# Rework of the `touched` stage: static loops, grouped LayerNorm scale computation, matmul straight from `sT`, wider PSUM rotation

A Trainium2 kernel in raw Bass, reviewed for correctness before it was run.

## The reference

~~~python
import numpy as np
import jax
import jax.numpy as jnp
def _softmax(x, axis=-1):
    return jax.nn.softmax(x, axis=axis)
def _gelu(x):
    return jax.nn.gelu(x, approximate=True)
def _silu(x):
    return jax.nn.silu(x)
def _sigmoid(x):
    return jax.nn.sigmoid(x)
def _layernorm(x, axis=-1, eps=1e-05):
    m = jnp.mean(x, axis=axis, keepdims=True)
    v = jnp.var(x, axis=axis, keepdims=True)
    return (x - m) / jnp.sqrt(v + eps)
def _scatter_add(tgt, idx, src, axis=0):
    return tgt.at[idx].add(src)
def _segment_sum(src, seg, n):
    return jax.ops.segment_sum(src, seg, n)
kernel_name = 'mk_gnn_resnorm_d2_gnn_r64_334504'
def setup_inputs(seed: int=0):
    np.random.seed(seed)
    _w = jnp.asarray
    def _rec_inputs():
        import jax
        import jax.numpy as jnp
        _gk = jax.random.key(seed)
        x = -0.0002117 + 1 * jax.random.normal(jax.random.fold_in(_gk, 1), (10000, 512), jnp.float32)
        src = jax.random.randint(jax.random.fold_in(_gk, 2), (5000,), 0, 10000, jnp.int32)
        dst = jax.random.randint(jax.random.fold_in(_gk, 3), (5000,), 0, 10000, jnp.int32)
        _o = jnp.argsort(dst, stable=True)
        src = src[_o]
        dst = dst[_o]
        edge_attr_20 = jax.random.uniform(jax.random.fold_in(_gk, 12), (5000, 20), jnp.float32, 0.0, 0.999999)
        edge_attr_3 = -0.0005747 + 0.998114 * jax.random.normal(jax.random.fold_in(_gk, 13), (5000, 3), jnp.float32)
        edge_weight = jax.random.uniform(jax.random.fold_in(_gk, 15), (5000,), jnp.float32, 0.0, 0.999973)
        return (x, src, dst, edge_attr_20, edge_attr_3, edge_weight)
    x, src, dst, edge_attr_20, edge_attr_3, edge_weight = _rec_inputs()
    def _L0_gnn_setup():
        import jax, jax.numpy as jnp
        import numpy as np
        BN_EPS = 1e-05
        N_NODES, N_EDGES, D, N_LAYERS = (50000, 6250, 512, 3)
        key = jax.random.key(seed)
        k_x, k_e, k_w = jax.random.split(key, 3)
        x = jax.random.normal(k_x, (N_NODES, D), dtype=jnp.float32)
        edge_index = jax.random.randint(k_e, (2, N_EDGES), 0, N_NODES, dtype=jnp.int64)
        W = jax.random.normal(k_w, (N_LAYERS, D, D), dtype=jnp.float32) * (1.0 / np.sqrt(D))
        b = jnp.zeros((N_LAYERS, D), dtype=jnp.float32)
        gamma = jnp.ones((N_LAYERS, D), dtype=jnp.float32)
        beta = jnp.zeros((N_LAYERS, D), dtype=jnp.float32)
        return {'x': x, 'edge_index': edge_index, 'W': W, 'b': b, 'gamma': gamma, 'beta': beta}
    _L0_gnn_all = _L0_gnn_setup()
    _L0_gnn_in = {k: v for k, v in _L0_gnn_all.items() if k in ('W', 'b', 'gamma', 'beta')}
    del _L0_gnn_all
    def _L1_gnn_setup():
        import jax, jax.numpy as jnp
        import numpy as np
        N_ATOMS = 5000
        N_EDGES = 50000
        C = 128
        F = 128
        N_RBF = 20
        LOG2 = float(np.log(2.0))
        Y0 = float(1.0 / np.sqrt(4.0 * np.pi))
        Y1_SCALE = float(np.sqrt(3.0 / (4.0 * np.pi)))
        def shifted_softplus(x):
            return jax.nn.softplus(x) - LOG2
        def _forward(x, idx_i, idx_j, f_ij, rcut_ij, r_ij, W_in2f_s, W_in2f_v, Wf1, bf1, Wf2, bf2, W1_s, W1_v, W2_s, W2_v):
            n = x.shape[0]
            e = r_ij.shape[0]
            xs = x[:, :C] @ (W_in2f_s / np.sqrt(C))
            xv = jnp.einsum('nci,cf->nfi', x[:, C:].reshape(n, C, 3), W_in2f_v) / np.sqrt(C)
            sj = xs[idx_j]
            vj = xv[idx_j]
            u = r_ij / jnp.linalg.norm(r_ij, axis=-1, keepdims=True)
            Yv = Y1_SCALE * u
            o0a = sj * Y0
            o0b = jnp.einsum('efi,ei->ef', vj, Yv) / np.sqrt(3.0)
            s2 = jnp.stack([o0a, o0b], axis=-1).reshape(e, 2 * F)
            ova = sj[:, :, None] * Yv[:, None, :]
            ovb = vj * Y0
            v2 = jnp.stack([ova, ovb], axis=2)
            w1 = jnp.cross(vj, Yv[:, None, :]) / np.sqrt(2.0)
            ax, ay, az = (vj[..., 0], vj[..., 1], vj[..., 2])
            bx, by, bz = (Yv[:, None, 0], Yv[:, None, 1], Yv[:, None, 2])
            t = jnp.stack([(ax * by + ay * bx) / np.sqrt(2.0), (ay * bz + az * by) / np.sqrt(2.0), (2.0 * az * bz - ax * bx - ay * by) / np.sqrt(6.0), (az * bx + ax * bz) / np.sqrt(2.0), (ax * bx - ay * by) / np.sqrt(2.0)], axis=-1)
            h = shifted_softplus(f_ij @ Wf1 + bf1)
            W = (h @ Wf2 + bf2) * rcut_ij[:, None]
            m_s = s2 * W[:, :2 * F]
            m_v = (v2.reshape(e, 2 * F, 3) * W[:, 2 * F:4 * F, None]).reshape(e, 6 * F)
            m_w = (w1 * W[:, 4 * F:5 * F, None]).reshape(e, 3 * F)
            m_t = (t * W[:, 5 * F:6 * F, None]).reshape(e, 5 * F)
            x_ij = jnp.concatenate([m_s, m_v, m_w, m_t], axis=1)
            agg = jax.ops.segment_sum(x_ij, idx_i, num_segments=n)
            S = agg[:, :2 * F] @ (W1_s / np.sqrt(2 * F))
            V = jnp.einsum('nmi,mc->nci', agg[:, 2 * F:8 * F].reshape(n, 2 * F, 3), W1_v) / np.sqrt(2 * F)
            S = shifted_softplus(S)
            S = S @ (W2_s / np.sqrt(C))
            V = jnp.einsum('nci,cd->ndi', V, W2_v) / np.sqrt(C)
            return jnp.concatenate([S, V.reshape(n, 3 * C)], axis=1)
        key = jax.random.key(seed)
        ks = jax.random.split(key, 16)
        f32 = jnp.float32
        x = jax.random.normal(ks[0], (N_ATOMS, 4 * C), f32)
        idx_i = jnp.sort(jax.random.randint(ks[1], (N_EDGES,), 0, N_ATOMS))
        idx_j = jax.random.randint(ks[2], (N_EDGES,), 0, N_ATOMS)
        f_ij = jax.random.uniform(ks[3], (N_EDGES, N_RBF), f32)
        rcut_ij = jax.random.uniform(ks[4], (N_EDGES,), f32)
        r_ij = jax.random.normal(ks[5], (N_EDGES, 3), f32)
        W_in2f_s = jax.random.normal(ks[6], (C, F), f32)
        W_in2f_v = jax.random.normal(ks[7], (C, F), f32)
        Wf1 = jax.random.normal(ks[8], (N_RBF, F), f32) / np.sqrt(N_RBF)
        bf1 = 0.1 * jax.random.normal(ks[9], (F,), f32)
        Wf2 = jax.random.normal(ks[10], (F, 6 * F), f32) / np.sqrt(F)
        bf2 = 0.1 * jax.random.normal(ks[11], (6 * F,), f32)
        W1_s = jax.random.normal(ks[12], (2 * F, C), f32)
        W1_v = jax.random.normal(ks[13], (2 * F, C), f32)
        W2_s = jax.random.normal(ks[14], (C, C), f32)
        W2_v = jax.random.normal(ks[15], (C, C), f32)
        return dict(x=x, idx_i=idx_i, idx_j=idx_j, f_ij=f_ij, rcut_ij=rcut_ij, r_ij=r_ij, W_in2f_s=W_in2f_s, W_in2f_v=W_in2f_v, Wf1=Wf1, bf1=bf1, Wf2=Wf2, bf2=bf2, W1_s=W1_s, W1_v=W1_v, W2_s=W2_s, W2_v=W2_v)
    _L1_gnn_all = _L1_gnn_setup()
    _L1_gnn_in = {k: v for k, v in _L1_gnn_all.items() if k in ('W_in2f_s', 'W_in2f_v', 'Wf1', 'bf1', 'Wf2', 'bf2', 'W1_s', 'W1_v', 'W2_s', 'W2_v')}
    del _L1_gnn_all
    return {'x': x, 'src': src, 'dst': dst, 'edge_attr_20': edge_attr_20, 'edge_attr_3': edge_attr_3, 'edge_weight': edge_weight, 'L0_gnn_W': _L0_gnn_in['W'], 'L0_gnn_b': _L0_gnn_in['b'], 'L0_gnn_gamma': _L0_gnn_in['gamma'], 'L0_gnn_beta': _L0_gnn_in['beta'], 'L1_gnn_W_in2f_s': _L1_gnn_in['W_in2f_s'], 'L1_gnn_W_in2f_v': _L1_gnn_in['W_in2f_v'], 'L1_gnn_Wf1': _L1_gnn_in['Wf1'], 'L1_gnn_bf1': _L1_gnn_in['bf1'], 'L1_gnn_Wf2': _L1_gnn_in['Wf2'], 'L1_gnn_bf2': _L1_gnn_in['bf2'], 'L1_gnn_W1_s': _L1_gnn_in['W1_s'], 'L1_gnn_W1_v': _L1_gnn_in['W1_v'], 'L1_gnn_W2_s': _L1_gnn_in['W2_s'], 'L1_gnn_W2_v': _L1_gnn_in['W2_v']}
def reference(x, src, dst, edge_attr_20, edge_attr_3, edge_weight, L0_gnn_W, L0_gnn_b, L0_gnn_gamma, L0_gnn_beta, L1_gnn_W_in2f_s, L1_gnn_W_in2f_v, L1_gnn_Wf1, L1_gnn_bf1, L1_gnn_Wf2, L1_gnn_bf2, L1_gnn_W1_s, L1_gnn_W1_v, L1_gnn_W2_s, L1_gnn_W2_v):
    import jax
    import jax.numpy as jnp
    def _L0_gnn_ref(x, W, b, gamma, beta, edge_index):
        import jax, jax.numpy as jnp
        import numpy as np
        BN_EPS = 1e-05
        N_NODES, N_EDGES, D, N_LAYERS = (50000, 6250, 512, 3)
        N = x.shape[0]
        loops = jnp.arange(N, dtype=edge_index.dtype)
        src = jnp.concatenate([edge_index[0], loops])
        dst = jnp.concatenate([edge_index[1], loops])
        deg = jax.ops.segment_sum(jnp.ones(src.shape, jnp.float32), dst, num_segments=N)
        dinv = jax.lax.rsqrt(deg)
        norm = dinv[src] * dinv[dst]
        for l in range(W.shape[0]):
            h = x @ W[l].T
            agg = jax.ops.segment_sum(h[src] * norm[:, None], dst, num_segments=N) + b[l]
            mean = jnp.mean(agg, axis=0)
            var = jnp.mean((agg - mean) ** 2, axis=0)
            xn = (agg - mean) * jax.lax.rsqrt(var + BN_EPS)
            x = jax.nn.relu(gamma[l] * xn + beta[l])
        return x
    def _L1_gnn_ref(x, idx_i, idx_j, f_ij, rcut_ij, r_ij, W_in2f_s, W_in2f_v, Wf1, bf1, Wf2, bf2, W1_s, W1_v, W2_s, W2_v):
        import jax, jax.numpy as jnp
        import numpy as np
        N_ATOMS = 5000
        N_EDGES = 50000
        C = 128
        F = 128
        N_RBF = 20
        LOG2 = float(np.log(2.0))
        Y0 = float(1.0 / np.sqrt(4.0 * np.pi))
        Y1_SCALE = float(np.sqrt(3.0 / (4.0 * np.pi)))
        def shifted_softplus(x):
            return jax.nn.softplus(x) - LOG2
        def _forward(x, idx_i, idx_j, f_ij, rcut_ij, r_ij, W_in2f_s, W_in2f_v, Wf1, bf1, Wf2, bf2, W1_s, W1_v, W2_s, W2_v):
            n = x.shape[0]
            e = r_ij.shape[0]
            xs = x[:, :C] @ (W_in2f_s / np.sqrt(C))
            xv = jnp.einsum('nci,cf->nfi', x[:, C:].reshape(n, C, 3), W_in2f_v) / np.sqrt(C)
            sj = xs[idx_j]
            vj = xv[idx_j]
            u = r_ij / jnp.linalg.norm(r_ij, axis=-1, keepdims=True)
            Yv = Y1_SCALE * u
            o0a = sj * Y0
            o0b = jnp.einsum('efi,ei->ef', vj, Yv) / np.sqrt(3.0)
            s2 = jnp.stack([o0a, o0b], axis=-1).reshape(e, 2 * F)
            ova = sj[:, :, None] * Yv[:, None, :]
            ovb = vj * Y0
            v2 = jnp.stack([ova, ovb], axis=2)
            w1 = jnp.cross(vj, Yv[:, None, :]) / np.sqrt(2.0)
            ax, ay, az = (vj[..., 0], vj[..., 1], vj[..., 2])
            bx, by, bz = (Yv[:, None, 0], Yv[:, None, 1], Yv[:, None, 2])
            t = jnp.stack([(ax * by + ay * bx) / np.sqrt(2.0), (ay * bz + az * by) / np.sqrt(2.0), (2.0 * az * bz - ax * bx - ay * by) / np.sqrt(6.0), (az * bx + ax * bz) / np.sqrt(2.0), (ax * bx - ay * by) / np.sqrt(2.0)], axis=-1)
            h = shifted_softplus(f_ij @ Wf1 + bf1)
            W = (h @ Wf2 + bf2) * rcut_ij[:, None]
            m_s = s2 * W[:, :2 * F]
            m_v = (v2.reshape(e, 2 * F, 3) * W[:, 2 * F:4 * F, None]).reshape(e, 6 * F)
            m_w = (w1 * W[:, 4 * F:5 * F, None]).reshape(e, 3 * F)
            m_t = (t * W[:, 5 * F:6 * F, None]).reshape(e, 5 * F)
            x_ij = jnp.concatenate([m_s, m_v, m_w, m_t], axis=1)
            agg = jax.ops.segment_sum(x_ij, idx_i, num_segments=n)
            S = agg[:, :2 * F] @ (W1_s / np.sqrt(2 * F))
            V = jnp.einsum('nmi,mc->nci', agg[:, 2 * F:8 * F].reshape(n, 2 * F, 3), W1_v) / np.sqrt(2 * F)
            S = shifted_softplus(S)
            S = S @ (W2_s / np.sqrt(C))
            V = jnp.einsum('nci,cd->ndi', V, W2_v) / np.sqrt(C)
            return jnp.concatenate([S, V.reshape(n, 3 * C)], axis=1)
        return _forward(x, idx_i, idx_j, f_ij, rcut_ij, r_ij, W_in2f_s, W_in2f_v, Wf1, bf1, Wf2, bf2, W1_s, W1_v, W2_s, W2_v)
    edge_index = jnp.stack([src, dst])
    x = _layernorm(x + _L0_gnn_ref(x, L0_gnn_W, L0_gnn_b, L0_gnn_gamma, L0_gnn_beta, edge_index), axis=-1)
    x = _layernorm(x + _L1_gnn_ref(x, src, dst, edge_attr_20, edge_weight, edge_attr_3, L1_gnn_W_in2f_s, L1_gnn_W_in2f_v, L1_gnn_Wf1, L1_gnn_bf1, L1_gnn_Wf2, L1_gnn_bf2, L1_gnn_W1_s, L1_gnn_W1_v, L1_gnn_W2_s, L1_gnn_W2_v), axis=-1)
    return x
_drawn_inputs = setup_inputs
def setup_inputs(seed=0):
    import zlib
    import numpy as np
    out = dict(_drawn_inputs(seed))
    spreads = {'L0_gnn_b': (0.0, 0.8), 'L0_gnn_gamma': (1.0, 0.2), 'L0_gnn_beta': (0.0, 0.1)}
    factors = {'edge_attr_20': 3.585,
     'edge_weight': 3.428,
     'L1_gnn_bf1': 8.0,
     'L1_gnn_bf2': 5.435,
     'L1_gnn_W1_s': 5.763,
     'L1_gnn_W2_s': 5.736}
    for name, (base, spread) in spreads.items():
        noise = np.random.default_rng([zlib.crc32(name.encode()), seed]).standard_normal(out[name].shape)
        drawn = base * np.exp(spread * noise) if base else spread * noise
        out[name] = jnp.asarray(drawn.astype(out[name].dtype))
    for name, factor in factors.items():
        out[name] = (out[name] * factor).astype(out[name].dtype)
    return out
~~~

## The kernel before

This version passed the check below.

Parts that the change does not touch are left out, as marked.

~~~python
from contextlib import ExitStack
import numpy as np
import concourse.bass as bass
from concourse import mybir
F32, F32R = mybir.dt.float32, mybir.dt.float32r
BF16, I32 = mybir.dt.bfloat16, mybir.dt.int32
ALU, ACT, AX = mybir.AluOpType, mybir.ActivationFunctionType, mybir.AxisListType
P = 128
BN_EPS = LN_EPS = 1e-5
LOG2 = float(np.log(2.0))
Y0 = float(1.0 / np.sqrt(4.0 * np.pi))
Y1_SCALE = float(np.sqrt(3.0 / (4.0 * np.pi)))
SKIP = 1 << 20
class Steps:
    def __init__(self, engine, sem, base=0):
        self.engine, self.sem, self.base, self.n = engine, sem, base, 0
    def link(self, instruction):
        instruction.then_inc(self.sem, 1)
        self.n += 1
        self.engine.wait_ge(self.sem, self.base + self.n)
class Machine:
    def __init__(self, nc, ctx, n_nodes, n_edges, d):
# ... lines 23 to 36 left out
    def sb(self, name, shape, dt=F32):
        return self.ctx.enter_context(self.nc.sbuf_tensor(name, shape, dt))
    def ps(self, name, shape, dt=F32):
        return self.ctx.enter_context(self.nc.psum_tensor(name, shape, dt))
    def sem(self, name):
        self.counters.append(self.nc.alloc_semaphore(name=name))
        return self.counters[-1]
    def dram(self, name, shape, dt=F32):
        return self.nc.dram_tensor(name, shape, dt).ap()
# ... lines 46 to 438 left out
def merge(m, k, layer, table, merged_dram, ready):
# ... lines 440 to 447 left out
    G = [a[:, c, :] for a in k.aggT for c in range(m.C)]
    O = [k.rows_out[r // 2][:, (r % 2) * D:(r % 2 + 1) * D] for r in range(4)]
# ... lines 450 to 534 left out
def dense(m, k, layer, table, out_table, merged_dram, scatter, ready, merging):
# ... lines 536 to 556 left out
    def sync(sp):
        def body(t):
# ... lines 559 to 566 left out
            if t.runs(-1):
                q = t.slot(-1, 2)
                sp.wait_ge(rows, 4 * (t.block(-1) + 1))
                sp.dma_start(at(dst, t.block(-1)), k.rows_out[q][:]).then_inc(put[q], 16)
        turns(sp, body, 0, NB, 4, (NB - 12) // 4, NB)
        for q in range(2):
            sp.wait_ge(put[q], 16 * (NB // 2))
    def gpsimd(pool):
        def shift(t):
# ... lines 576 to 580 left out
        def body(t):
# ... lines 582 to 591 left out
            if t.runs(4):
                nc.gpsimd.tensor_copy(n.idx[t.slot(4, 4)][:], n.row[:, bass.ds(4 * (b + 1), 4)]).then_inc(staged, 1)
            for j in range(4):
                pool.indirect_dma_start(k.Cb[q][:, quarter[j]], None, merged_dram,
                                        bass.IndirectOffsetOnAxis(ap=n.idx[t.slot(3, 4)][:, j:j + 1], axis=0),
                                        bounds_check=m.EPAD - 1, oob_is_err=False).then_inc(got[q], 16)
            if norm and not first:
                shift(t)
            if scatter is not None:
                scatter.pair(pool, t, 3)
        nc.gpsimd.tensor_copy(n.idx[0][:], n.row[:, 0:4]).then_inc(staged, 1)
        if scatter is not None:
            scatter.begin(m, pool)
# ... lines 605 to 607 left out
    def vector(dve):
        def body(t):
            if isinstance(t.group, int) and t.s == -2:
                merging.mend_rows(dve)
            for j in range(4):
# ... lines 613 to 619 left out
                if norm and t.runs(3):
                    r = t.slot(3, 4)
                    if j == 0:
                        dve.wait_ge(read[r], 16 * (t.round(3, 4) + 1))
                    nc.vector.tensor_tensor(k.R[r][:, quarter[j]], k.R[r][:, quarter[j]], k.scale[:],
                                            ALU.mult).then_inc(scaled, 1)
                if t.runs(2):
                    b, r, q = t.block(2), t.slot(2, 4), t.slot(2, 2)
                    if j == 0:
                        dve.wait_ge(got[q], 64 * (t.round(2, 2) + 1))
                    dve.wait_ge(weighted, 4 * b + j + 1)
                    nc.vector.scalar_tensor_tensor(k.R[r][:, quarter[j]], k.Cb[q][:, quarter[j]],
                                                   n.edge_w[:, bass.ds(4 * b + j, 1)], k.R[r][:, quarter[j]],
                                                   ALU.mult, ALU.add).then_inc(joined, 1)
                if t.runs(0):
# ... lines 635 to 637 left out
                    if isinstance(t.group, int) and b == NB - 1:
                        view = view.rearrange("p (j n) -> p j n", j=4)[:, :, 0:m.TP]
                    nc.vector.bn_stats(k.stat[:, j, bass.ds(6 * b, 6)], view).then_inc(counted, 1)
        run(dve, body)
        dve.wait_ge(counted, 4 * NB)
    def scalar(act):
        def body(t):
            for j in range(4):
# ... lines 646 to 651 left out
                if t.runs(2):
# ... lines 653 to 655 left out
                    else:
                        act.wait_ge(read[r], 16 * (t.round(2, 4) + 1))
                    nc.scalar.activation(k.R[r][:, quarter[j]], k.R[r][:, quarter[j]],
                                         ACT.Relu if norm else ACT.Copy,
                                         scale=n.self_w[:, bass.ds(4 * b + j, 1)]).then_inc(weighted, 1)
                if t.runs(0):
                    b, q = t.block(), t.slot(0, 2)
                    act.wait_ge(product, 4 * b + j + 1)
                    ge(act, back, 4 * (b - 1))
                    ge(act, counted, 4 * (b - 1))
                    nc.scalar.copy(k.aggT[q][:, j, :], k.ps_b[j % 2][:]).then_inc(copied, 1)
                if t.runs(-1):
                    b, q = t.block(-1), t.slot(-1, 2)
# ... lines 669 to 672 left out
                    ge(act, put[q], 16 * t.round(-1, 2))
                    nc.scalar.copy(k.rows_out[q][:, quarter[j]], k.ps_c[j % 2][:]).then_inc(rows, 1)
        run(act, body)
    def tensor(pe):
# ... lines 677 to 756 left out
@stage
def finish_gcn(m, k, n_layers, table, x_dram, x2_dram, out_dram, prep):
    nc, D, NB = m.nc, m.D, m.NB
    f = k.fin
# ... lines 761 to 772 left out
    def tail(t, off):
        return isinstance(t.group, int) and t.block(off) == NB - 1
    def run(engine, body):
        turns(engine, body, -4, NB - 1, 4, (NB - 8) // 4, NB)
    prep.begin()
    norm = prepare(m, k, n_layers, None)
    with nc.Block() as block:
        @block.sync
        def _(sp):
# ... lines 782 to 799 left out
            for q in range(2):
                sp.wait_ge(put[q], 32 * (NB // 2))
        @block.gpsimd
        def _(pool):
# ... lines 804 to 813 left out
        def _(dve):
# ... lines 815 to 817 left out
            def body(t):
                prep.vector_early(dve, t)
                if t.runs(1):
# ... lines 821 to 823 left out
                    ge(dve, outed, 4 * (b - 1))
                    nc.vector.reciprocal(f.rstd[q][:], f.std[q][:]).then_inc(small, 1)
                    dve.wait_ge(small, 3 * b + 1)
                    nc.vector.scalar_tensor_tensor(f.nmr[q][:], f.mv[q][:, :, 0], -1.0, f.rstd[q][:],
                                                   ALU.mult, ALU.mult).then_inc(small, 1)
                    nc.vector.tensor_tensor(f.v2[q][:], f.mv[q][:, :, 1], f.rstd[q][:], ALU.mult).then_inc(small, 1)
                    dve.wait_ge(small, 3 * b + 3)
                    nc.vector.tensor_tensor(f.v2[q][:], f.v2[q][:], f.rstd[q][:], ALU.mult).then_inc(var2, 1)
                if t.runs(2):
                    b, r, q = t.block(2), t.slot(2, 4), t.slot(2, 2)
                    dve.wait_ge(xread[q], 16 * (t.round(2, 2) + 1))
                    for j in range(4):
                        dve.wait_ge(relued, 4 * b + j + 1)
# ... lines 837 to 842 left out
                    for j in range(4):
                        nc.vector.bn_aggr(f.mv[q][:, j, :], f.st[:, j, :]).then_inc(moments, 1)
                if t.runs(1):
                    b, q = t.block(1), t.slot(1, 2)
                    dve.wait_ge(root2, b + 1)
                    nc.vector.reciprocal(f.rstd2[q][:], f.std2[q][:]).then_inc(ready, 1)
                if t.runs(3):
                    r = t.slot(3, 4)
                    dve.wait_ge(read[r], 16 * (t.round(3, 4) + 1))
                    for j in range(4):
                        nc.vector.tensor_tensor(k.R[r][:, quarter[j]], k.R[r][:, quarter[j]], k.scale[:],
# ... lines 854 to 858 left out
        def _(act):
            norm.scalar(act)
            def body(t):
                prep.scalar_turn(act, t)
                if t.runs(1):
                    b, q = t.block(1), t.slot(1, 2)
                    act.wait_ge(moments, 4 * b + 4)
                    nc.scalar.activation(f.std[q][:], f.mv[q][:, :, 1], ACT.Sqrt, bias=k.eps[:, 0:1]).then_inc(root1, 1)
                if t.runs(2):
                    b, r = t.block(2), t.slot(2, 4)
# ... lines 869 to 871 left out
                if t.runs(1):
                    b, q = t.block(1), t.slot(1, 2)
                    act.wait_ge(var2, b + 1)
                    nc.scalar.activation(f.std2[q][:], f.v2[q][:], ACT.Sqrt, bias=k.eps[:, 0:1]).then_inc(root2, 1)
                if t.runs(0):
                    b, r, q = t.block(), t.slot(0, 4), t.slot(0, 2)
                    act.wait_ge(ready, b + 1)
                    ge(act, put[q], 32 * t.round(0, 2))
                    for j in range(4):
                        nc.scalar.activation(k.rows_out[q][:, quarter[j]], k.R[r][:, quarter[j]], ACT.Identity,
                                             scale=f.rstd[q][:, j:j + 1], bias=f.nmr[q][:, j:j + 1]).then_inc(normed, 1)
                    act.wait_ge(normed, 4 * b + 4)
                    act.dma_start(at(x2, b), k.rows_out[q][:]).then_inc(put[q], 16)
                    for j in range(4):
                        nc.scalar.activation(f.out[q][:, quarter[j]], k.rows_out[q][:, quarter[j]], ACT.Copy,
                                             scale=f.rstd2[q][:, j:j + 1]).then_inc(outed, 1)
                    act.wait_ge(outed, 4 * b + 4)
                    if tail(t, 0):
                        act.dma_start(out_tail, f.out[q][0:m.TP, :]).then_inc(put[q], 16)
                    else:
                        act.dma_start(at(out_full, b), f.out[q][:]).then_inc(put[q], 16)
            run(act, body)
            prep.scalar_end(act)
# ... lines 895 to 899 left out
class EdgePrep:
# ... lines 901 to 959 left out
    def vector_end(self, dve):
# ... lines 961 to 963 left out
        for i in range(4):
            part = slice(i * m.EPAD // 4, (i + 1) * m.EPAD // 4)
            dve.wait_ge(s["log"], i + 1)
            nc.vector.scalar_tensor_tensor(l.hT[:, part], l.big[:, part], -LOG2, l.hT[:, part], ALU.add, ALU.add).then_inc(s["made"], 1)
        dve.wait_ge(s["made"], 4)
    def coefficients(self, dve):
# ... lines 970 to 979 left out
        v.link(nc.vector.tensor_tensor(l.yv[:], r, r, ALU.mult))
        nc.vector.tensor_reduce(l.n2[:], l.yv[:], axis=AX.X, op=ALU.add).then_inc(s["squares"], 1)
        dve.wait_ge(s["loaded"], 16 * len(self.loads))
        root_c, root_2f = 1.0 / float(np.sqrt(P)), 1.0 / float(np.sqrt(2 * P))
        for w, c in ((l.Ws, root_c), (l.Wv, root_c), (l.W2s, root_c), (l.W2v, root_c), (l.W1s, root_2f), (l.W1v, root_2f)):
            nc.vector.tensor_scalar(w[:], w[:], c, None, ALU.mult).then_inc(s["wt"], 1)
        dve.wait_ge(s["root"], 1)
        v.link(nc.vector.reciprocal(l.n2[:], l.norm[:]))
        v.link(nc.vector.tensor_tensor(l.yv[:], r, l.n2[:].unsqueeze(2).to_broadcast([P, ET, 3]), ALU.mult))
# ... lines 989 to 996 left out
    def leave(self, act, g, q):
        nc, l, s, k = self.m.nc, self.l, self.s, self.k
        act.wait_ge(s["hps"], g + 1)
        nc.scalar.activation(l.big[:, bass.ds(4 * P * g, 4 * P)], k.ps_c[q][:], ACT.Abs, bias=l.bf1[:, 0:1]).then_inc(s["absd"], 1)
        act.wait_ge(s["spread"], g + 1)
        nc.scalar.copy(l.rows[:, bass.ds(4 * P * g + 4, 4 * P)], k.ps_a[q][:]).then_inc(s["keys"], 1)
    def scalar_turn(self, act, t):
        if self.starts(t):
            act.wait_ge(self.s["squares"], 1)
            self.m.nc.scalar.activation(self.l.norm[:], self.l.n2[:], ACT.Sqrt).then_inc(self.s["root"], 1)
        elif t.runs(0) and t.s % 2 == 0:
            g, q = self.unit(t)
            self.leave(act, g - 1, 1 - q)
    def scalar_end(self, act):
# ... lines 1011 to 1014 left out
        for i in range(4):
            nc.scalar.activation(l.big[:, part[i]], l.big[:, part[i]], ACT.Exp, scale=-1.0).then_inc(s["exp"], 1)
        for i in range(4):
            act.wait_ge(s["exp"], i + 1)
            nc.scalar.activation(l.big[:, part[i]], l.big[:, part[i]], ACT.Ln, bias=k.ones[:, 0:1]).then_inc(s["log"], 1)
        act.wait_ge(s["keys"], self.groups)
    def tensor(self, pe):
# ... lines 1022 to 1029 left out
        i.then_inc(s["wprod"], 1)
        def group(g, q):
            pe.wait_ge(s["staged"], g + 1)
            nc.tensor.transpose(k.ps_b[q][:, 0:P], l.fst[q][:].rearrange("p a b -> p (a b)"), k.ident[:]).then_inc(s["turned"], 1)
# ... lines 1034 to 1040 left out
            nc.tensor.matmul(k.ps_a[q][:], k.ones[:], l.diag[q][:].rearrange("p a b -> p (a b)"),
                             start=True, stop=True).then_inc(s["spread"], 1)
        group(0, 0)
        group(1, 1)
# ... lines 1045 to 1048 left out
def messages(m, k, l, x2_dram):
# ... lines 1050 to 1054 left out
    G, own = ([a[r][:] for r in range(4)] for a in (l.G, l.own))
    def run(engine, body, first=-3, last=ET):
        turns(engine, body, first, last, 4, ET // 4 - 2, ET)
    with nc.Block() as block:
        @block.gpsimd
        def _(pool):
            def body(t):
                if t.runs(3):
# ... lines 1063 to 1067 left out
                    pool.indirect_dma_start(G[r], None, x2_dram,
                                            bass.IndirectOffsetOnAxis(ap=l.idx[r][:, 0:1], axis=0)).then_inc(got[r], 16)
                if t.runs(1):
                    b, r = t.block(1), t.slot(1, 4)
# ... lines 1072 to 1074 left out
                    if t.runs(2):
                        nc.gpsimd.tensor_copy(l.idx2[t.slot(2, 4)][:], l.src[:, bass.ds(b + 1, 1)]).then_inc(s["own_staged"], 1)
                    pool.indirect_dma_start(own[r], None, x2_dram,
                                            bass.IndirectOffsetOnAxis(ap=l.idx2[r][:, 0:1], axis=0)).then_inc(own_got[r], 16)
            nc.gpsimd.tensor_copy(l.idx[0][:], l.dst[:, 0:1]).then_inc(s["staged"], 1)
            nc.gpsimd.tensor_copy(l.idx2[0][:], l.src[:, 0:1]).then_inc(s["own_staged"], 1)
            run(pool, body)
        @block.tensor
        def _(pe):
            def body(t):
# ... lines 1085 to 1107 left out
                if t.runs(2):
                    b, q, r = t.block(2), t.slot(2, 2), t.slot(2, 4)
                    pe.wait_ge(got[r], 16 * (t.round(2, 4) + 1))
                    ge(pe, s["xT"], b)
                    for c in range(4):
                        src = G[r][:, 0:P] if c == 0 else G[r][:, P:D].rearrange("p (c i) -> p i c", i=3)[:, c - 1, :]
                        i = nc.tensor.transpose(l.ps[0][:, c * P:(c + 1) * P], src, k.ident[:])
                    i.then_inc(s["turned"], 1)
                    pe.wait_ge(s["hcopy"], b + 1)
                    ge(pe, s["wb"], b)
                    nc.tensor.matmul(l.ps[1][:], l.hb[q][:], l.Wf2[:], start=True, stop=True).then_inc(s["filt"], 1)
                    pe.wait_ge(s["xT"], b + 1)
                    ge(pe, s["msg"], b - 1)
# ... lines 1121 to 1126 left out
        def _(act):
            def body(t):
                if t.runs(2):
                    b, q = t.block(2), t.slot(2, 2)
                    ge(act, s["filt"], b - 1)
                    nc.scalar.copy(l.hb[q][:], l.hT[:, bass.ds(P * b, P)]).then_inc(s["hcopy"], 1)
                if t.runs(1):
                    b, q = t.block(1), t.slot(1, 2)
                    act.wait_ge(s["wb"], b + 1)
                    ge(act, s["msg"], b - 1)
                    nc.scalar.activation(l.gate[q][:], l.Wb[q][:, 2 * P:4 * P].rearrange("p (f c) -> p c f", c=2)[:, 1, :],
                                         ACT.Copy, scale=l.c_0[:, bass.ds(b, 1)]).then_inc(s["gate"], 1)
                    act.wait_ge(s["u"], b + 1)
                    ge(act, s["sums"], b - 1)
                    for i in range(3):
                        nc.scalar.activation(l.msg[q][:, 2 + i, :], l.u[q][:], ACT.Copy,
                                             scale=l.c_v[:, bass.ds(b, 1), i]).then_inc(s["side"], 1)
                if t.runs(-1):
                    b, r = t.block(-1), t.slot(-1, 4)
                    act.wait_ge(s["outs"], b + 1)
                    nc.scalar.copy(l.sT[:, bass.ds(P * b, P)], l.ps[7][:, 0:P]).then_inc(s["scalars"], 1)
                    act.wait_ge(own_got[r], 16 * (t.round(-1, 4) + 1))
                    nc.scalar.copy(l.X[:, bass.ds(b, 1), 0:P].rearrange("p a f -> p (a f)"), own[r][:, 0:P]).then_inc(s["scalars"], 1)
                if t.runs(2):
                    b, q = t.block(2), t.slot(2, 2)
                    act.wait_ge(s["turned"], b + 1)
                    ge(act, s["maps"], b - 1)
                    nc.scalar.copy(l.xT[q][:], l.ps[0][:].rearrange("p (c n) -> p c n", c=4)).then_inc(s["xT"], 1)
            run(act, body)
            act.wait_ge(s["scalars"], 2 * ET)
        @block.vector
        def _(dve):
            def body(t):
# ... lines 1160 to 1178 left out
                    dve.wait_ge(s["dot"], 3 * b + 1)
                    nc.vector.scalar_tensor_tensor(l.dot[:], v[1], l.c_s[:, bass.ds(b, 1), 1], l.dot[:], ALU.mult, ALU.add).then_inc(s["dot"], 1)
                    dve.wait_ge(s["gate"], b + 1)
                    nc.vector.tensor_tensor(l.msg[q][:, 5:8, :], l.ps[2 + q][:, P:4 * P].rearrange("p (i f) -> p i f", i=3),
                                            l.gate[q][:].unsqueeze(1).to_broadcast([P, 3, P]), ALU.mult)
                    dve.wait_ge(s["dot"], 3 * b + 2)
                    nc.vector.scalar_tensor_tensor(l.dot[:], v[2], l.c_s[:, bass.ds(b, 1), 2], l.dot[:], ALU.mult, ALU.add).then_inc(s["dot"], 1)
                    dve.wait_ge(s["dot"], 3 * b + 3)
                    nc.vector.tensor_tensor(l.msg[q][:, 1, :], l.dot[:], fs[:, 1, :], ALU.mult).then_inc(s["msg"], 1)
                if t.runs(0):
                    b, q = t.block(), t.slot(0, 2)
                    dve.wait_ge(s["sums"], b + 1)
                    dve.wait_ge(s["same"], 2 * b + 2)
                    ge(dve, s["outs"], b - 1)
                    ge(dve, s["agg"], 8 * b)
                    for c in range(8):
                        nc.vector.scalar_tensor_tensor(l.agg[q][:, c, :], l.cont[q][:], l.agg[1 - q][:, c, P - 1:P],
                                                       l.ps[4 + c // 4][:, (c % 4) * P:(c % 4 + 1) * P],
                                                       ALU.mult, ALU.add).then_inc(s["agg"], 1)
                if t.runs(-1):
                    b, r = t.block(-1), t.slot(-1, 4)
                    dve.wait_ge(s["outs"], b + 1)
                    dve.wait_ge(own_got[r], 16 * (t.round(-1, 4) + 1))
                    nc.vector.tensor_tensor(l.X[:, bass.ds(b, 1), P:D].rearrange("p a (d i) -> p (a d) i", i=3),
                                            own[r][:, P:D].rearrange("p (d i) -> p d i", i=3),
                                            l.ps[6][:, 0:3 * P].rearrange("p (i d) -> p d i", i=3), ALU.add).then_inc(s["kept"], 1)
                if t.runs(2):
                    b, q = t.block(2), t.slot(2, 2)
                    dve.wait_ge(s["filt"], b + 1)
                    nc.vector.tensor_tensor(l.Wb[q][:], l.ps[1][:], l.bf2[:], ALU.add).then_inc(s["wb"], 1)
            nc.vector.memset(l.agg[1][:], 0.0).then_inc(s["none"], 1)
            dve.wait_ge(s["none"], 1)
            run(dve, body)
            dve.wait_ge(s["kept"], ET)
@stage
def touched(m, k, l, out_dram):
    nc, ET = m.nc, m.ET
    mag = l.rows[:, 0:m.EPAD]
    names = ("mag", "exp", "log", "pos", "plus", "vec", "hcopy", "prod", "ysum", "stats", "aggr", "root", "rec", "nmr", "done", "idx2")
    s = {n: m.sem(f"tch_{n}") for n in names}
    RING = 8
    put = [m.sem(f"tch_put{r}") for r in range(RING)]
    parts = 4
    part = [slice(i * m.EPAD // parts, (i + 1) * m.EPAD // parts) for i in range(parts)]
    def x_row(b):
        return l.X[:, bass.ds(b, 1), :].rearrange("p a f -> p (a f)")
    def run(engine, body, first=-3, last=ET):
        turns(engine, body, first, last, 8, ET // 8 - 2, ET, 8)
    with nc.Block() as block:
        @block.scalar
        def _(act):
            for i in range(parts):
                nc.scalar.activation(mag[:, part[i]], l.sT[:, part[i]], ACT.Abs).then_inc(s["mag"], 1)
            for i in range(parts):
                act.wait_ge(s["mag"], i + 1)
                nc.scalar.activation(mag[:, part[i]], mag[:, part[i]], ACT.Exp, scale=-1.0).then_inc(s["exp"], 1)
            for i in range(parts):
                act.wait_ge(s["exp"], i + 1)
                nc.scalar.activation(mag[:, part[i]], mag[:, part[i]], ACT.Ln, bias=k.ones[:, 0:1]).then_inc(s["log"], 1)
            act.wait_ge(s["plus"], parts)
            def body(t):
                if t.runs(3):
                    b, q = t.block(3), t.slot(3, 2)
                    ge(act, s["prod"], b - 1)
                    nc.scalar.copy(l.hb[q][:], l.sT[:, bass.ds(P * b, P)]).then_inc(s["hcopy"], 1)
                if t.runs(0):
                    b, q = t.block(), t.slot(0, 2)
                    act.wait_ge(s["aggr"], b + 1)
                    nc.scalar.activation(l.std[q][:], l.mv[q][:, 1:2], ACT.Sqrt, bias=k.eps[:, 0:1]).then_inc(s["root"], 1)
                if t.runs(-1):
                    b, q, r = t.block(-1), t.slot(-1, 2), t.slot(-1, RING)
                    act.wait_ge(s["nmr"], b + 1)
                    ge(act, put[r], 16 * t.round(-1, RING))
                    nc.scalar.activation(l.Y[r], x_row(b), ACT.Identity, scale=l.rstd[q][:], bias=l.nmr[q][:]).then_inc(s["done"], 1)
            run(act, body)
        @block.gpsimd
        def _(pool):
            ge(pool, s["vec"], 3)
            def body(t):
                if t.runs(-1):
                    b, r, r_next = t.block(-1), t.slot(-1, RING), t.slot(0, RING)
                    ge(pool, s["idx2"], b + 1)
                    ge(pool, s["done"], b + 1)
                    ge(pool, put[r_next], 16 * t.round(0, RING))
                    if t.runs(0):
                        nc.gpsimd.tensor_copy(l.idx2[r_next][:], l.row[:, bass.ds(b + 1, 1)]).then_inc(s["idx2"], 1)
                    pool.indirect_dma_start(out_dram, bass.IndirectOffsetOnAxis(ap=l.idx2[r][:, 0:1], axis=0), l.Y[r], None,
                                            bounds_check=m.N - 1, oob_is_err=False).then_inc(put[r], 16)
            nc.gpsimd.tensor_copy(l.idx2[0][:], l.row[:, 0:1]).then_inc(s["idx2"], 1)
            run(pool, body)
            for r in range(RING):
                ge(pool, put[r], 16 * (ET // RING))
        @block.tensor
        def _(pe):
            def body(t):
                if t.runs(3):
                    b, q = t.block(3), t.slot(3, 2)
                    pe.wait_ge(s["hcopy"], b + 1)
                    ge(pe, s["ysum"], b - 1)
                    nc.tensor.matmul(l.ps[q][:, 0:P], l.hb[q][:], l.W2s[:], start=True, stop=True).then_inc(s["prod"], 1)
            run(pe, body)
        @block.vector
        def _(dve):
            v = Steps(dve, s["vec"])
            v.link(nc.vector.tensor_tensor(l.more[:], l.skey[:], l.next[:], ALU.is_equal))
            v.link(nc.vector.scalar_tensor_tensor(l.rowf[:], l.more[:], float(SKIP), l.skey[:], ALU.mult, ALU.add))
            v.link(nc.vector.tensor_copy(l.row[:], l.rowf[:]))
            for i in range(parts):
                dve.wait_ge(s["mag"], i + 1)
                nc.vector.tensor_scalar(l.sT[:, part[i]], l.sT[:, part[i]], 0.0, None, ALU.max).then_inc(s["pos"], 1)
            dve.wait_ge(s["pos"], parts)
            for i in range(parts):
                dve.wait_ge(s["log"], i + 1)
                nc.vector.scalar_tensor_tensor(l.sT[:, part[i]], mag[:, part[i]], -LOG2, l.sT[:, part[i]],
                                               ALU.add, ALU.add).then_inc(s["plus"], 1)
            def body(t):
                b = t.block()
                if t.runs(1):
                    dve.wait_ge(s["ysum"], b + 2)
                if t.runs(0):
                    dve.wait_ge(s["stats"], b + 1)
                    ge(dve, s["aggr"], b)
                    ge(dve, s["nmr"], b - 1)
                if t.runs(2):
                    x = l.X[:, bass.ds(b + 2, 1), 0:P].rearrange("p a f -> p (a f)")
                    dve.wait_ge(s["prod"], b + 3)
                    nc.vector.tensor_tensor(x, x, l.ps[t.slot(2, 2)][:, 0:P], ALU.add).then_inc(s["ysum"], 1)
                if t.runs(1):
                    nc.vector.bn_stats(l.st[t.slot(1, 2)][:], x_row(b + 1)).then_inc(s["stats"], 1)
                if t.runs(0):
                    q = t.slot(0, 2)
                    nc.vector.bn_aggr(l.mv[q][:], l.st[q][:]).then_inc(s["aggr"], 1)
                if t.runs(-1):
                    b, q = t.block(-1), t.slot(-1, 2)
                    dve.wait_ge(s["root"], b + 1)
                    ge(dve, s["done"], b - 1)
                    nc.vector.reciprocal(l.rstd[q][:], l.std[q][:]).then_inc(s["rec"], 1)
                    dve.wait_ge(s["rec"], b + 1)
                    nc.vector.scalar_tensor_tensor(l.nmr[q][:], l.mv[q][:, 0:1], -1.0, l.rstd[q][:], ALU.mult, ALU.mult).then_inc(s["nmr"], 1)
            run(dve, body)
class Bag:
    pass
def build(nc, x, src, dst, attr20, attr3, weight, W, b, gamma, beta, net, out):
    n_nodes, d = x.shape
    n_edges, = src.shape
    n_layers = W.shape[0]
    n_rbf = attr20.shape[1]
    with ExitStack() as whole:
        m = Machine(nc, whole, n_nodes, n_edges, d)
        ET, NC, EPAD = m.ET, m.NCOL, m.EPAD
        width = 6 + n_rbf
        agg = [m.dram(f"agg{i}", [m.NPAD, d]) for i in range(2)]
        merged_dram = m.dram("merged", [EPAD, d])
        x2_dram = m.dram("x2", [m.NPAD, d])
        dinv_dram = m.dram("dinv_rows", [m.NPAD, 1])
        by_dst = m.dram("by_dst", [EPAD, 2], I32)
        by_src = m.dram("by_src", [EPAD + 1, width], I32)
        k = Bag()
        k.ident, k.ones, k.before, k.after, k.count = (m.sb(n, [P, P]) for n in ("ident", "ones", "before", "after", "count"))
        k.part, k.eps = m.sb("part", [P, 1]), m.sb("eps", [P, 1])
        constants(m, k)
        k.node = n = Bag()
        n.dinv, n.self_w, n.edge_w = (m.sb(f"node_{s}", [P, NC]) for s in ("dinv", "self_w", "edge_w"))
        n.row = m.sb("node_row", [P, NC], I32)
        n.idx = [m.sb(f"node_idx{q}", [P, 4], I32) for q in range(4)]
        bn = k.bn = Bag()
        bn.mv = m.sb("bn_mv", [P, m.C, 2])
        bn.std, bn.mean, bn.scale, bn.shift = (m.sb(f"bn_{s}", [P, m.C]) for s in ("std", "mean", "scale", "shift"))
        k.param = m.sb("param", [P, 3, n_layers * m.C])
        l = Bag()
        l.edges = m.sb("l_edges", [P, ET, width], I32)
        l.pay = l.edges[:].bitcast(F32)
        l.rows, l.hT = m.sb("l_rows", [P, EPAD + 4]), m.sb("l_hT", [P, EPAD])
        l.skey, l.next, l.more, l.rowf = (m.sb(f"l_{s}", [P, ET]) for s in ("skey", "next", "more", "rowf"))
        l.src, l.dst, l.row, l.nexti = (m.sb(f"l_{s}", [P, ET], I32) for s in ("src", "dst", "row", "nexti"))
        l.Ws, l.Wv, l.W2s = (m.sb(f"l_{s}", [P, P]) for s in ("Ws", "Wv", "W2s"))
# ... lines 1355 to 1411 left out
            w.diag = [k.rows_out[q][:, 0:4 * P].rearrange("p (a b) -> p a b", a=4) for q in range(2)]
            w.ps_row = k.ps_a
            sorted_edges(m, k, "dst", by_dst, 2, 1, e.rows, e.skey, e.pair)
            with ExitStack() as inner:
                m.ctx = inner
                k.whi, k.wlo = m.sb("whi", [P, m.C, d], F32R), m.sb("wlo", [P, m.C, d], F32R)
                k.yhi = [m.sb(f"yhi{q}", [P, m.C, 4 * P], F32R) for q in range(2)]
                k.ylo = [m.sb(f"ylo{q}", [P, m.C, 4 * P], F32R) for q in range(2)]
                k.aggT = [m.sb(f"aggT{q}", [P, m.C, 4 * P]) for q in range(2)]
                table = x
                for layer in range(n_layers):
                    layer_stage(m, k, layer, dinv_dram, by_dst, W, table, agg[layer % 2], merged_dram, rows_by_src if layer == 0 else None)
                    table = agg[layer % 2]
            m.ctx = part
            f = k.fin = Bag()
            f.out = [m.sb(f"fin_out{q}", [P, 4 * d]) for q in range(2)]
            f.st = m.sb("fin_st", [P, 4, 6])
            f.mv = [m.sb(f"fin_mv{q}", [P, 4, 2]) for q in range(2)]
            f.std, f.rstd, f.nmr, f.v2, f.std2, f.rstd2 = ([m.sb(f"fin_{s}{q}", [P, 4]) for q in range(2)]
                                                           for s in ("std", "rstd", "nmr", "v2", "std2", "rstd2"))
            prep.scratch()
            finish_gcn(m, k, n_layers, table, x, x2_dram, out, prep)
        edge_sort.close()
        with ExitStack() as part:
            m.ctx = part
            l.sT = m.sb("l_sT", [P, EPAD])
            l.X = m.sb("l_X", [P, ET, d])
            l.G = [m.sb(f"l_G{r}", [P, d]) for r in range(4)]
            l.idx = [m.sb(f"l_idx{r}", [P, 1], I32) for r in range(4)]
            l.idx2 = [m.sb(f"l_idx2{r}", [P, 1], I32) for r in range(8)]
            l.own = [m.sb(f"l_own{r}", [P, d]) for r in range(4)]
            two = lambda s, shape: [m.sb(f"l_{s}{q}", shape) for q in range(2)]
            l.same, l.cont, l.u, l.hb, l.gate = (two(s, [P, P]) for s in ("same", "cont", "u", "hb", "gate"))
            l.xT, l.Wb = two("xT", [P, 4, P]), two("Wb", [P, 4 * P])
            l.msg, l.agg = two("msg", [P, 8, P]), two("agg", [P, 8, P])
            l.dot = m.sb("l_dot", [P, P])
            l.st, l.mv = two("st", [P, 6]), two("mv", [P, 2])
            l.std, l.rstd, l.nmr = (two(s, [P, 1]) for s in ("std", "rstd", "nmr"))
            l.Y = [a[:, 4 * h:4 * h + 4, :].rearrange("p a b -> p (a b)") for a in l.msg + l.agg for h in range(2)]
            l.ps = [m.ps(f"l_ps{i}", [P, 512]) for i in range(8)]
            messages(m, k, l, x2_dram)
            touched(m, k, l, out)
@stage
def load_edges(m, k, payload, arrays, params, by_src, n_layers):
    nc, ET = m.nc, m.ET
    filled, loaded = m.sem("pay_filled"), m.sem("pay_loaded")
    with ExitStack() as stack, nc.Block() as block:
        @block.vector
        def _(dve):
            nc.vector.memset(payload[:].bitcast(F32), 1.0).then_inc(filled, 1)
            nc.vector.memset(k.eps[:], LN_EPS).then_inc(filled, 1)
            dve.wait_ge(filled, 2)
            nc.vector.memset(payload[:, :, 0:2], m.NPAD - 1).then_inc(filled, 1)
            nc.vector.memset(k.sort.key[:], -1).then_inc(filled, 1)
        @block.sync
        def _(sp):
            stack.enter_context(nc.allow_non_contiguous_dma(reason="edge payloads and parameters, once"))
            n, at_word = 0, 0
            sp.wait_ge(filled, 4)
            for a in arrays:
                if len(a.shape) == 1:
                    a = a.rearrange("(e o) -> e o", o=1)
                wide = a.shape[1]
                to = payload[0:m.EP, :, at_word:at_word + wide]
                if a.dtype == F32:
                    to = to.bitcast(F32)
                sp.dma_start(to, a.rearrange("(p t) w -> p t w", t=ET)).then_inc(loaded, 16)
                at_word += wide
                n += 16
            for i, a in enumerate(params):
                for layer in range(n_layers):
                    sp.dma_start(k.param[:, i, layer * m.C:(layer + 1) * m.C],
                                 a[layer].rearrange("(c p) -> p c", p=P)).then_inc(loaded, 16)
                    n += 16
            sp.dma_start(by_src[m.EPAD:m.EPAD + 1, 0:2], k.sort.key[0:1, 0:2]).then_inc(loaded, 16)
            sp.wait_ge(loaded, n + 16)
NET = ["W_in2f_s", "W_in2f_v", "Wf1", "bf1", "Wf2", "bf2", "W1_s", "W1_v", "W2_s", "W2_v"]
_INS = ["x", "src", "dst", "edge_attr_20", "edge_attr_3", "edge_weight", "L0_gnn_W", "L0_gnn_b",
# ... lines 1490 to 1494 left out
def kernel(**inputs):
# ... lines 1496 to 1500 left out
    for name in _INS:
        a = np.ascontiguousarray(inputs[name])
        arrays[f"in_{name}"] = a
        args[name] = nc.dram_tensor(f"in_{name}", a.shape, _mybir.dt.from_np(a.dtype), kind="ExternalInput").ap()
    out = nc.dram_tensor("out_0", inputs["x"].shape, F32, kind="ExternalOutput").ap()
# ... lines 1506 to 1509 left out
~~~

## The change

The final stage over touched nodes is unrolled with Python loops instead of the `turns` machinery, so column offsets are static. This lets the matmul read `l.sT` directly and lets the scatter take its row numbers directly from `l.row`, removing two staging copies. Per-block mean, variance and scale get one column per block, so Sqrt, reciprocal and shift run once per group of four blocks. The matmul rotates over four PSUM banks and may start as soon as its quarter of the softplus is ready.

~~~diff
--- before.py
+++ after.py
@@ -1211,20 +1211,17 @@
             run(dve, body)
             dve.wait_ge(s["kept"], ET)
 @stage
 def touched(m, k, l, out_dram):
-    nc, ET = m.nc, m.ET
+    nc, ET, D = m.nc, m.ET, m.D
     mag = l.rows[:, 0:m.EPAD]
-    names = ("mag", "exp", "log", "pos", "plus", "vec", "hcopy", "prod", "ysum", "stats", "aggr", "root", "rec", "nmr", "done", "idx2")
+    names = ("mag", "exp", "log", "pos", "plus", "vec", "prod", "ysum", "stats", "aggr", "root", "rec", "nmr", "done")
     s = {n: m.sem(f"tch_{n}") for n in names}
-    RING = 8
+    RING, GS, parts = 8, 4, 4
+    NG, per = ET // GS, ET // parts
     put = [m.sem(f"tch_put{r}") for r in range(RING)]
-    parts = 4
     part = [slice(i * m.EPAD // parts, (i + 1) * m.EPAD // parts) for i in range(parts)]
-    def x_row(b):
-        return l.X[:, bass.ds(b, 1), :].rearrange("p a f -> p (a f)")
-    def run(engine, body, first=-3, last=ET):
-        turns(engine, body, first, last, 8, ET // 8 - 2, ET, 8)
+    group = [slice(g * GS, (g + 1) * GS) for g in range(NG)]
     with nc.Block() as block:
         @block.scalar
         def _(act):
             for i in range(parts):
@@ -1234,50 +1231,35 @@
                 nc.scalar.activation(mag[:, part[i]], mag[:, part[i]], ACT.Exp, scale=-1.0).then_inc(s["exp"], 1)
             for i in range(parts):
                 act.wait_ge(s["exp"], i + 1)
                 nc.scalar.activation(mag[:, part[i]], mag[:, part[i]], ACT.Ln, bias=k.ones[:, 0:1]).then_inc(s["log"], 1)
-            act.wait_ge(s["plus"], parts)
-            def body(t):
-                if t.runs(3):
-                    b, q = t.block(3), t.slot(3, 2)
-                    ge(act, s["prod"], b - 1)
-                    nc.scalar.copy(l.hb[q][:], l.sT[:, bass.ds(P * b, P)]).then_inc(s["hcopy"], 1)
-                if t.runs(0):
-                    b, q = t.block(), t.slot(0, 2)
-                    act.wait_ge(s["aggr"], b + 1)
-                    nc.scalar.activation(l.std[q][:], l.mv[q][:, 1:2], ACT.Sqrt, bias=k.eps[:, 0:1]).then_inc(s["root"], 1)
-                if t.runs(-1):
-                    b, q, r = t.block(-1), t.slot(-1, 2), t.slot(-1, RING)
-                    act.wait_ge(s["nmr"], b + 1)
-                    ge(act, put[r], 16 * t.round(-1, RING))
-                    nc.scalar.activation(l.Y[r], x_row(b), ACT.Identity, scale=l.rstd[q][:], bias=l.nmr[q][:]).then_inc(s["done"], 1)
-            run(act, body)
+            def root(g):
+                act.wait_ge(s["aggr"], GS * (g + 1))
+                nc.scalar.activation(l.std[:, group[g]], l.mv[:, group[g], 1], ACT.Sqrt, bias=k.eps[:, 0:1]).then_inc(s["root"], 1)
+            root(0)
+            for g in range(NG):
+                if g + 1 < NG:
+                    root(g + 1)
+                act.wait_ge(s["nmr"], g + 1)
+                for b in range(GS * g, GS * g + GS):
+                    ge(act, put[b % RING], 16 * (b // RING))
+                    nc.scalar.activation(l.Y[b % RING], l.X[:, b, :], ACT.Identity,
+                                         scale=l.rstd[:, b:b + 1], bias=l.nmr[:, b:b + 1]).then_inc(s["done"], 1)
         @block.gpsimd
         def _(pool):
             ge(pool, s["vec"], 3)
-            def body(t):
-                if t.runs(-1):
-                    b, r, r_next = t.block(-1), t.slot(-1, RING), t.slot(0, RING)
-                    ge(pool, s["idx2"], b + 1)
-                    ge(pool, s["done"], b + 1)
-                    ge(pool, put[r_next], 16 * t.round(0, RING))
-                    if t.runs(0):
-                        nc.gpsimd.tensor_copy(l.idx2[r_next][:], l.row[:, bass.ds(b + 1, 1)]).then_inc(s["idx2"], 1)
-                    pool.indirect_dma_start(out_dram, bass.IndirectOffsetOnAxis(ap=l.idx2[r][:, 0:1], axis=0), l.Y[r], None,
-                                            bounds_check=m.N - 1, oob_is_err=False).then_inc(put[r], 16)
-            nc.gpsimd.tensor_copy(l.idx2[0][:], l.row[:, 0:1]).then_inc(s["idx2"], 1)
-            run(pool, body)
+            for b in range(ET):
+                ge(pool, s["done"], b + 1)
+                pool.indirect_dma_start(out_dram, bass.IndirectOffsetOnAxis(ap=l.row[:, b:b + 1], axis=0), l.Y[b % RING], None,
+                                        bounds_check=m.N - 1, oob_is_err=False).then_inc(put[b % RING], 16)
             for r in range(RING):
                 ge(pool, put[r], 16 * (ET // RING))
         @block.tensor
         def _(pe):
-            def body(t):
-                if t.runs(3):
-                    b, q = t.block(3), t.slot(3, 2)
-                    pe.wait_ge(s["hcopy"], b + 1)
-                    ge(pe, s["ysum"], b - 1)
-                    nc.tensor.matmul(l.ps[q][:, 0:P], l.hb[q][:], l.W2s[:], start=True, stop=True).then_inc(s["prod"], 1)
-            run(pe, body)
+            for b in range(ET):
+                pe.wait_ge(s["plus"], b // per + 1)
+                ge(pe, s["ysum"], b - 3)
+                nc.tensor.matmul(l.ps[b % 4][:, 0:P], l.sT[:, P * b:P * (b + 1)], l.W2s[:], start=True, stop=True).then_inc(s["prod"], 1)
         @block.vector
         def _(dve):
             v = Steps(dve, s["vec"])
             v.link(nc.vector.tensor_tensor(l.more[:], l.skey[:], l.next[:], ALU.is_equal))
@@ -1286,37 +1268,33 @@
             for i in range(parts):
                 dve.wait_ge(s["mag"], i + 1)
                 nc.vector.tensor_scalar(l.sT[:, part[i]], l.sT[:, part[i]], 0.0, None, ALU.max).then_inc(s["pos"], 1)
             dve.wait_ge(s["pos"], parts)
-            for i in range(parts):
+            def plus(i):
                 dve.wait_ge(s["log"], i + 1)
                 nc.vector.scalar_tensor_tensor(l.sT[:, part[i]], mag[:, part[i]], -LOG2, l.sT[:, part[i]],
                                                ALU.add, ALU.add).then_inc(s["plus"], 1)
-            def body(t):
-                b = t.block()
-                if t.runs(1):
+            def scales(g):
+                dve.wait_ge(s["root"], g + 1)
+                nc.vector.reciprocal(l.rstd[:, group[g]], l.std[:, group[g]]).then_inc(s["rec"], 1)
+                dve.wait_ge(s["rec"], g + 1)
+                nc.vector.scalar_tensor_tensor(l.nmr[:, group[g]], l.mv[:, group[g], 0], -1.0, l.rstd[:, group[g]],
+                                               ALU.mult, ALU.mult).then_inc(s["nmr"], 1)
+            for i in range(parts):
+                plus(i)
+            for b in range(-2, ET):
+                if b + 2 < ET:
+                    dve.wait_ge(s["prod"], b + 3)
+                    nc.vector.tensor_tensor(l.X[:, b + 2, 0:P], l.X[:, b + 2, 0:P], l.ps[(b + 2) % 4][:, 0:P], ALU.add).then_inc(s["ysum"], 1)
+                if 0 <= b + 1 < ET:
                     dve.wait_ge(s["ysum"], b + 2)
-                if t.runs(0):
+                    nc.vector.bn_stats(l.st[(b + 1) % 2][:], l.X[:, b + 1, :]).then_inc(s["stats"], 1)
+                if b >= 0:
                     dve.wait_ge(s["stats"], b + 1)
-                    ge(dve, s["aggr"], b)
-                    ge(dve, s["nmr"], b - 1)
-                if t.runs(2):
-                    x = l.X[:, bass.ds(b + 2, 1), 0:P].rearrange("p a f -> p (a f)")
-                    dve.wait_ge(s["prod"], b + 3)
-                    nc.vector.tensor_tensor(x, x, l.ps[t.slot(2, 2)][:, 0:P], ALU.add).then_inc(s["ysum"], 1)
-                if t.runs(1):
-                    nc.vector.bn_stats(l.st[t.slot(1, 2)][:], x_row(b + 1)).then_inc(s["stats"], 1)
-                if t.runs(0):
-                    q = t.slot(0, 2)
-                    nc.vector.bn_aggr(l.mv[q][:], l.st[q][:]).then_inc(s["aggr"], 1)
-                if t.runs(-1):
-                    b, q = t.block(-1), t.slot(-1, 2)
-                    dve.wait_ge(s["root"], b + 1)
-                    ge(dve, s["done"], b - 1)
-                    nc.vector.reciprocal(l.rstd[q][:], l.std[q][:]).then_inc(s["rec"], 1)
-                    dve.wait_ge(s["rec"], b + 1)
-                    nc.vector.scalar_tensor_tensor(l.nmr[q][:], l.mv[q][:, 0:1], -1.0, l.rstd[q][:], ALU.mult, ALU.mult).then_inc(s["nmr"], 1)
-            run(dve, body)
+                    nc.vector.bn_aggr(l.mv[:, b, :], l.st[b % 2][:]).then_inc(s["aggr"], 1)
+                    if b % GS == 1 and b >= GS:
+                        scales(b // GS - 1)
+            scales(NG - 1)
 class Bag:
     pass
 def build(nc, x, src, dst, attr20, attr3, weight, W, b, gamma, beta, net, out):
     n_nodes, d = x.shape
@@ -1444,10 +1422,10 @@
             l.same, l.cont, l.u, l.hb, l.gate = (two(s, [P, P]) for s in ("same", "cont", "u", "hb", "gate"))
             l.xT, l.Wb = two("xT", [P, 4, P]), two("Wb", [P, 4 * P])
             l.msg, l.agg = two("msg", [P, 8, P]), two("agg", [P, 8, P])
             l.dot = m.sb("l_dot", [P, P])
-            l.st, l.mv = two("st", [P, 6]), two("mv", [P, 2])
-            l.std, l.rstd, l.nmr = (two(s, [P, 1]) for s in ("std", "rstd", "nmr"))
+            l.st, l.mv = two("st", [P, 6]), m.sb("l_mv", [P, ET, 2])
+            l.std, l.rstd, l.nmr = (m.sb(f"l_{s}", [P, ET]) for s in ("std", "rstd", "nmr"))
             l.Y = [a[:, 4 * h:4 * h + 4, :].rearrange("p a b -> p (a b)") for a in l.msg + l.agg for h in range(2)]
             l.ps = [m.ps(f"l_ps{i}", [P, 512]) for i in range(8)]
             messages(m, k, l, x2_dram)
             touched(m, k, l, out)
~~~

## The check

The check is the build for the chip, then a run in the instruction-level simulator with its race detector on. The run must end, and the outputs must be finite and agree with the reference within bounds. The ways it can end:

A. it passes
B. a data race: two accesses to the same memory (SBUF, PSUM or DRAM) that nothing orders, a PSUM bank conflict among them
C. a semaphore race: a wait that different increments can meet, or an increment or clear that is not ordered with a wait and can change what the wait sees
D. deadlock or hang: instructions wait on each other for ever, whether the build finds the cycle, the simulator stops, or the run times out
E. NaN or inf turns up in an output or on the way
F. wrong values: finite, but they differ from the reference by more than the check allows
G. a read of memory that was never written or still holds another tile's data, or an access out of bounds
H. the build refuses the kernel: no space, an operand or instruction that the hardware rules do not allow, or a check of the builder such as low-precision accumulation
I. the chip stops the program with an error

## The review, before the run

Sizes: 5000 edges loaded as `(p t)` give ET = 40, EPAD = 5120, NG = 10 and per = 10.

**Matmul input.** Each part of `sT` has 1280 columns, or ten blocks. `pe.wait_ge(s["plus"], b // per + 1)` therefore names the right quarter. DVE writes only other columns meanwhile. Safe.

**PSUM.** Block b writes `l.ps[b % 4]`, last read by the add of block b-4. `ge(pe, s["ysum"], b - 3)` means adds 0..b-4 are finished. DVE waits for `prod` at index + 1. No bank is touched by two engines at once.

**X.** The add of block b+1 is the (b+2)-th `ysum`, and `bn_stats` waits for b+2. ACT reads X only after `nmr`, which lies downstream of `aggr`, `stats` and `ysum`. Safe.

**mv, std, rstd, nmr.** These are now one column per block, so no slot is reused.
- `root(g)` waits for `aggr` at 4(g+1).
- `scales(g)` waits for `root` at g+1, which also orders DVE's own read of `mv`.
- `rec` orders `rstd` before the shift, and ACT waits for `nmr` at g+1.

**Deadlock.** `scales(0)` runs at b=5, `scales(8)` at b=37 and `scales(9)` after the loop. Each needs a `root` that depends only on earlier `aggr` counts and on the ring of earlier groups. `root(g+1)` before the `nmr` wait needs `aggr` 4(g+2). DVE reaches that at b = 4g+7, and the `scales(g)` before it, at b = 4g+5, needs only `root(g)`. DVE never waits for `done`. No cycle.

**Y ring and scatter.** ACT waits `put[b % RING]` at 16*(b//8), so scatter b-8 has landed before Y is overwritten. Five scatters per slot give the final 80. Index columns are static slices of `l.row`, ordered by `vec` >= 3; `dense` already passes column slices as indices. Each put semaphore has one DMA in flight.

**st, the doubtful buffer.** `l.st` still has two slots while its consumer protocol has changed. In iteration b, `bn_stats(l.st[(b + 1) % 2]...)` writes the slot that `bn_aggr(l.mv[:, b - 1, :], l.st[(b - 1) % 2])` read at the end of iteration b-1.

The earlier code had `ge(dve, s["aggr"], b)` before this write; the new code has no wait on `aggr` on DVE at all.

Take b=1. Iteration 0 ends with the aggregation of block 0 reading `st[0]`. Iteration 1 waits `prod` >= 4, issues the add of block 3, waits `ysum` >= 3 and issues `bn_stats` of block 2 into `st[0]`. `ysum` 3 belongs to the add of block 2, issued before that aggregation. `prod` 4 depends on no aggregation either.

The later `s["stats"]` wait comes after the write, and covers DVE only through the statistics of block b. Only the iterations after a `scales` call are covered by accident: the `rec` increment comes from an instruction issued after the aggregation.

The write-after-read is therefore ordered by DVE program order alone. The code around it does not rely on that. The old stage guarded its same-engine write-after-reads on these two buffers, `st` by `aggr` and `mv` by `nmr`. The Trainium skill's Vector engine page says the drain between two DVE operations is not a visibility fence, though what it measured was read-after-write. A detector that wants a semaphore between two overlapping accesses reports this pair. One that accepts in-order reads lets it pass, and the values would probably be right. This place deserves the least trust.

**Space, shapes, numerics.** The wider columns add roughly half a kilobyte per partition. X alone takes 80 KiB of a rather full SBUF, so a small space risk remains. Operands stay fp32, the arithmetic is unchanged, and `mv[:, group, 0]` gives [P, 4] like the operands beside it. `mv`, `std`, `rstd` and `nmr` are written before they are read.

Chances: A 0.36, B 0.55, C 0.02, D 0.01, E 0.005, F 0.015, G 0.01, H 0.025, I 0.005.

Forecast: B

## The result

The version failed with a data race.

~~~text
RaceCondition: Single-core race (core 0)
WRITE(l_st0) without proper synchronization with prior op READ(l_st0) which is DVE instruction #2917, but this WRITE is only synchronized with DVE instructions through #2915.
Prior Instruction I-18163 : DVE BNStatsAggregate wait:S[tch_stats]>=1 out=[dt.float32@l_mv_set:[[80, 128], [1, 2]]] in=[dt.float32@l_st0_set:[[6, 128], [1, 6]]]  update:S[tch_aggr]++1
Current Instruction I-18167 : DVE BNStats wait:S[tch_ysum]>=3 out=[dt.float32@l_st0_set:[[6, 128], [1, 6]]] in=[dt.float32@l_X_set+1024:[[20480, 128], [1, 512]]]  update:S[tch_stats]++1
~~~

## The repair

A later version passed the same check. Against the failing version:

~~~diff
--- before.py
+++ after.py
@@ -1281,18 +1281,19 @@
                                                ALU.mult, ALU.mult).then_inc(s["nmr"], 1)
             for i in range(parts):
                 plus(i)
             for b in range(-2, ET):
                 if b + 2 < ET:
                     dve.wait_ge(s["prod"], b + 3)
                     nc.vector.tensor_tensor(l.X[:, b + 2, 0:P], l.X[:, b + 2, 0:P], l.ps[(b + 2) % 4][:, 0:P], ALU.add).then_inc(s["ysum"], 1)
                 if 0 <= b + 1 < ET:
                     dve.wait_ge(s["ysum"], b + 2)
+                    ge(dve, s["aggr"], b)
                     nc.vector.bn_stats(l.st[(b + 1) % 2][:], l.X[:, b + 1, :]).then_inc(s["stats"], 1)
                 if b >= 0:
                     dve.wait_ge(s["stats"], b + 1)
                     nc.vector.bn_aggr(l.mv[:, b, :], l.st[b % 2][:]).then_inc(s["aggr"], 1)
                     if b % GS == 1 and b >= GS:
                         scales(b // GS - 1)
             scales(NG - 1)
 class Bag:
     pass
~~~

## Why

The fault is a missing wait on reuse of the two-slot buffer `l.st`. In iteration `b`, DVE runs `nc.vector.bn_stats(l.st[(b + 1) % 2][:], l.X[:, b + 1, :])`. That slot was last read in the iteration before, by its `nc.vector.bn_aggr(l.mv[:, b, :], l.st[b % 2][:])` for what is now block `b - 1`. No wait on `aggr` is left on DVE, so, except right after a `scales` call, program order alone separates the read from the write.

The first iteration that can show this is `b = 1`. Block 0's statistics go into slot 0 in iteration -1 and block 1's into slot 1 in iteration 0, so neither overwrites anything that an aggregation has read. The message names exactly this pair:

- The prior operation waits for `tch_stats` >= 1. `dve.wait_ge(s["stats"], b + 1)` gives 1 at `b = 0`, so it is the aggregation of block 0, reading `l_st0`.
- The current operation waits for `tch_ysum` >= 3. `dve.wait_ge(s["ysum"], b + 2)` gives 3 at `b = 1`. Its input starts at `l_X` + 1024, which is 2 x 512, so it is the statistics of block 2. The slot is (1 + 1) % 2 = 0.

The end of the synchronized range fits too. In code order, iteration 0 issues the add of block 2, then the statistics of block 1, then the aggregation of block 0. If the tool counts just these operations, they are #2915, #2916 and #2917. The third `ysum` increment comes from the add of block 2. Waiting for it covers DVE through #2915, two short of the reader.

The other waits on the way do not help. The `prod` wait before the next add is met by TensorE, whose matmuls wait for `plus` and `ysum` and never for an aggregation. The `stats` wait stands after the write.

The earlier version had the order. Its body ran `ge(dve, s["aggr"], b)` ahead of the `bn_stats` for block `b + 1`. The rewrite removed it together with `ge(dve, s["nmr"], b - 1)`. That second removal was sound, because it guarded the two-slot `mv`, which now has a column for every block. `l.st` stayed at two slots, so its guard was still needed.

The repair is one line, `ge(dve, s["aggr"], b)`, directly before `bn_stats`. Aggregations of blocks 0 to `b - 1` make `b` increments, so the count includes the slot's last reader and nothing later. The awaited instruction was issued earlier on the same engine and does not depend on the new write, so the wait adds no cycle. It puts a real completion order between read and write, so it cures the fault and does not merely silence the check. The repaired version passed. No other line differs, so the unrolled loops, the four-bank PSUM rotation, the grouped scales and the direct index columns did not have to be undone.

The tool printed only one pair. By the code, the same gap recurs in later iterations. The exceptions are those right after a `scales` call, where the wait for `rec` follows a later DVE instruction. That is not run separately. One `l.st` slot per block would also remove the reuse (not run).

## On a chip

Probably only the checker objects, but nothing shown settles it. In every affected iteration from 1 to 37 the add of block `b + 2` lies between the six-element read and the write, and in iteration 38 the instructions of `scales(8)` do. The Trainium skill's Vector engine page measured stale reads only for an unsynchronized read after a write, where one intervening Vector instruction removed them; it reports no measurement of a write that follows an earlier instruction's read.

## The review in hindsight

The review named the cause and the letter. The deciding step was to list which `ysum`, `prod` and `stats` increments each DVE wait can rest on and ask whether any is issued after the aggregation that last read the slot. Taking `b = 1` with numbers gave block 2, slot 0 and `ysum` >= 3, all of which the message repeats. Comparing with the old `ge(dve, s["aggr"], b)` confirmed that a guard had gone while the slot count stayed at two.

ET = 40 was also right: the message's rows of 80 elements for `l_mv` and 20480 for `l_X` agree with it.

One small slip has no bearing on the result. The wider columns were put at "roughly half a kilobyte per partition". At ET = 40, `l_mv` takes 320 bytes and `std`, `rstd` and `nmr` take 160 each, 800 bytes in all, about 760 more than the data of the old slots.

The review left 0.36 on a pass because it was open whether the detector accepts in-order execution for a write after a read on one engine. The run shows that it does not.

## What to carry to other kernels

When a loop is rewritten and waits are dropped, pair each dropped wait with every buffer it guarded, and check whether that buffer still reuses a slot and what orders the reuse now. Here `mv` became one column per block and lost its need, while `st` stayed at two slots and kept it. For this race detector, program order on the Vector engine did not order a write after a read: look for an explicit drain, or a wait that rests on an increment issued by the last reader or by a later Vector compute instruction, and check the wait's count on the first trip that reuses the slot and on the later ones.
